# Interleaved state-space, delta-rule and feed-forward layers over eight sequences

A Trainium2 kernel in raw Bass, and a series of changes to it. Each change is traced through the code, then its result is given.

Each of eight sequences passes through a state-space layer, a feed-forward pass, a delta-rule attention layer and a final feed-forward pass. On each compute engine `window` merges an attention generator with a feed-forward generator: at every attention step it issues that step first and then the feed-forward slices below `done`, from a plan made by `spread`. TensorE writes feed-forward products to the four `F` banks and attention products to the four `Q` banks, which Activation and Vector read, while Pool forms the low parts of the hidden slices and the reciprocal roots. Semaphores wrapped in `Signal` carry counts per batch or per pass and order producers and consumers across engines. Inside the delta stage `Q[1]` holds the u and w products and the transpose of u, and `Q[2]` the output that `bn_stats` and `normed_o` read.

## The inputs

The reference program's inputs, by name, type and shape:

~~~text
L0_attn_a_x: float32 [8, 512, 256]
L0_attn_a_W_in: float32 [256, 1160]
L0_attn_a_W_out: float32 [512, 256]
L0_attn_a_dt_bias: float32 [8]
L0_attn_a_A_log: float32 [8]
L0_attn_a_D_skip: float32 [8]
L0_attn_a_norm_weight: float32 [512]
L0_attn_b_Wq: float32 [256, 256]
L0_attn_b_Wk: float32 [256, 256]
L0_attn_b_Wv: float32 [256, 256]
L0_attn_b_Wb: float32 [256, 8]
L0_attn_b_ln_w: float32 [256]
L0_attn_b_ln_b: float32 [256]
L0_ffn_w1_w: float32 [1024, 256]
L0_ffn_w1_s: float32 [1024]
L0_ffn_w2_w: float32 [1024, 256]
L0_ffn_w2_s: float32 [1024]
L0_ffn_h1_w: float32 [1024, 1024]
L0_ffn_h1_s: float32 [1024]
L0_ffn_h2_w: float32 [1024, 1024]
L0_ffn_h2_s: float32 [1024]
L0_ffn_w3_w: float32 [256, 1024]
L0_ffn_w3_s: float32 [256]
~~~

## The kernel

This version passes the check below. Parts that the changes do not touch are left out, as marked.

~~~python
from contextlib import ExitStack
import concourse.bass as bass
from concourse import mybir
F32 = mybir.dt.float32
F32R = mybir.dt.float32r
BF16 = mybir.dt.bfloat16
ALU = mybir.AluOpType
ACT = mybir.ActivationFunctionType
AX = mybir.AxisListType
P = 128
B, L, D = 8, 512, 256
NT = L // P
SLOTS = 3
EPS = 1e-5
H, HP, N = 8, 64, 64
DI = H * HP
PAIRS = 16
W_IN = 2 * DI + 2 * N + H
DH, HD = 8, 32
BLK = 32
NB = P // BLK
G = 2
W_QKVB = 3 * D + DH
HID = 1024
KT = HID // P
TOK = 256
UNITS = L // TOK
SLICES = KT + KT // 2 + KT // 2 + 1 + 1
HSLICES = KT + KT // 2 + KT // 2
SSM_STEPS = 8
D1_STEPS, SUB_STEPS, D2_STEPS = 5, BLK - 1, 2 * NB + 1
SUB0 = D1_STEPS * NT
D20 = SUB0 + SUB_STEPS + 2
U_AHEAD, WT_AHEAD = 3, 5
TAIL = 1.0
UNIT = [(1, 1.0)] * KT + [(0.5, 2.0)] * (2 * KT) + [(1, 0.5)] + [(0.5, 2.0)] * 2
D2_END = D20 + D2_STEPS * NT
SSM_END = SSM_STEPS * NT
def spread(shares, units):
    parts = UNIT * units
    total, whole = sum(c for _, c in parts), sum(shares)
    plan, spent, due, i = [], 0, 0, 0
    for share in shares:
        due += share * total / whole
        done = 0
        while i < len(parts) and spent + parts[i][1] / 2 <= due + 1e-6:
            done += parts[i][0]
            spent += parts[i][1]
            i += 1
        plan.append(done)
    plan[-1] += sum(p for p, _ in parts[i:])
    return plan
def shares(d1, inverse, gap, d2):
    return ([v * d1 / (11.8 * NT) for v in (2.8, 4, 2, 2, 1)] * NT + [inverse / 10]
            + [inverse * 0.9 / (SUB_STEPS - 1)] * (SUB_STEPS - 1) + [gap / 2] * 2 + [d2 / (D2_STEPS * NT)] * (D2_STEPS * NT))
def ssm_shares(whole):
    return [v * whole / (24.6 * NT) for v in (1, 5.9, 8.7, 3, 2, 3, 1, 0)] * NT
FIRST_PLAN = spread(ssm_shares(89), UNITS)
PEEL_PLAN = spread(shares(45, 15, 4, 20) + ssm_shares(49.5), 3)
BODY_PLAN = spread(shares(57, 22, 5, 25) + ssm_shares(69), 4)
LATE_PLAN = spread(shares(57, 22, 5, 49.5), 3)
LAST_PLAN = spread(shares(45, 12, 3, 29), 2)
PI = 3.141592653589793
TWO_PI_HI = 6.28125
TWO_PI_LO = 2 * PI - TWO_PI_HI
MAGIC = 1.5 * 2.0 ** 23
PI_SAFE = 3.1415925
FAR = 30000.0
class Signal:
    def __init__(self, handle, per_batch, credit=0):
        self.handle, self.per_batch, self.credit = handle, per_batch, credit
    def at(self, b, n):
        return b * self.per_batch + (n + self.credit)
class Own:
    def __init__(self, eng, sem):
        self.eng, self.sem, self.n = eng, sem, 0
    def restart(self):
        self.eng.sem_clear(self.sem)
        self.n = 0
# ... lines 80 to 83 left out
class Steps:
    def __init__(self, steps):
        self.steps = steps
        self.next = next(steps, None)
    def before(self, position):
        while self.next is not None and self.next < position:
            self.next = next(self.steps, None)
# ... lines 91 to 96 left out
def window(attention, ffn, plan):
    att, mlp, done = Steps(attention), Steps(ffn), 0
    for step, slices in enumerate(plan):
        att.before(step + 1)
        done += slices
        mlp.before(done)
    mlp.before(done + 1)
def alone(stage):
    for _ in stage:
        pass
def bcast(ap, axis, n):
    shape = list(ap.unsqueeze(axis).shape)
    shape[axis] = n
    return ap.unsqueeze(axis).broadcast_to(shape)
def hybrid_kernel(nc, x_in, w_in, w_out, dt_bias, a_log, d_skip, norm_w, wqkvb, ln_w, ln_b,
                  w1, w1s, w2, w2s, h1, h1s, h2, h2s, w3, w3s, a_scr, t_scr, out):
    with ExitStack() as ctx:
        def sb(name, shape, dt=F32):
            return ctx.enter_context(nc.sbuf_tensor(name, shape, dt))
        def sem(name):
            return ctx.enter_context(nc.semaphore(name))
# ... lines 118 to 170 left out
        with ExitStack() as ssm:
            def sa(name, shape, dt=F32):
                return ssm.enter_context(nc.sbuf_tensor(name, shape, dt))
# ... lines 174 to 210 left out
        with ExitStack() as dl:
            def sd(name, shape, dt=F32):
                return dl.enter_context(nc.sbuf_tensor(name, shape, dt))
# ... lines 214 to 226 left out
            with ExitStack() as d1:
                def s1_(name, shape):
                    return d1.enter_context(nc.sbuf_tensor(name, shape, F32))
# ... lines 230 to 238 left out
            with ExitStack() as d2:
                def s2_(name, shape):
                    return d2.enter_context(nc.sbuf_tensor(name, shape, F32))
                au = s2_("au", [P, BLK, BLK])
                prod = s2_("prod", [P, BLK * BLK // 4])
            with ExitStack() as d3:
                def s3_(name, shape):
                    return d3.enter_context(nc.sbuf_tensor(name, shape, F32))
                tbd = s3_("tbd", [P, DH, P])
                pbd = s3_("pbd", [P, DH, P])
                uT = s3_("uT", [P, G, P])
                tif = ti[:].rearrange("p j i -> p (j i)")
                u_sb = [s3_("u_sb", [P, DH, HD])[:], tif[:, 0:D].rearrange("p (h d) -> p h d", h=DH)]
                wT = [s3_("wT", [P, G, P])[:], tif[:, D:2 * D].rearrange("p (g n) -> p g n", g=G)]
                sbd = xTd
                on = xnd
        F = [ctx.enter_context(nc.psum_tensor(f"F{i}", [P, 512], F32)) for i in range(4)]
        Q = [ctx.enter_context(nc.psum_tensor(f"Q{i}", [P, 512], F32)) for i in range(4)]
# ... lines 257 to 333 left out
        d_pc = Signal(sem("d_pc"), NT)
        d_ast = Signal(sem("d_ast"), NT * NB * 16)
        d_aun = Signal(sem("d_aun"), 16)
        d_inv = Signal(sem("d_inv"), 1)
        d_tst = Signal(sem("d_tst"), 16)
        d_tbd = Signal(sem("d_tbd"), NT * NB * 16)
        d_pbd = Signal(sem("d_pbd"), NT)
        d_uwp = Signal(sem("d_uwp"), NT)
        d_uwc = Signal(sem("d_uwc"), NT)
        d_uTp = Signal(sem("d_uTp"), NT)
        d_ur = Signal(sem("d_ur"), NT)
        d_ws = Signal(sem("d_ws"), NT * NB)
        d_u = Signal(sem("d_u"), NT * NB)
        d_sp = Signal(sem("d_sp"), NT * NB)
        d_s = Signal(sem("d_s"), NT * NB)
        d_o = Signal(sem("d_o"), NT)
        d_ost = Signal(sem("d_ost"), NT)
        d_ors = Signal(sem("d_ors"), NT)
# ... lines 352 to 356 left out
        t_store = t_scr.rearrange("t c h j i -> (t c h) (j i)")
        t_load = t_scr.rearrange("t c h j i -> t c j h i")
        def uw_step(t):
            return D20 + D2_STEPS * (t - 1) + U_AHEAD if t else D20 - 2
        def wt_step(t):
            return D20 + D2_STEPS * (t - 1) + WT_AHEAD if t else D20 - 1
        def ws_rows(c, g):
            r = BLK * ((c + 1 + g) % 4)
            return slice(r, r + BLK)
        block = ctx.enter_context(nc.Block())
        def ffn_dst(j):
            if j < KT:
                return hA_hi[:, j:j + 1, :], hA_lo[:, j:j + 1, :], 1
            if j < KT + KT // 2:
                k = 2 * (j - KT)
                return hB_hi[:, k:k + 2, :], hB_lo[:, k:k + 2, :], 2
            k = 2 * (j - KT - KT // 2)
            return hA_hi[:, k:k + 2, :], hA_lo[:, k:k + 2, :], 2
        XT_SLICE, W3_SLICE = HSLICES, HSLICES + 1
        def bank_of(s):
            return F[(s + 1) % 4]
        @block.sync
        def _(sp):
# ... lines 380 to 388 left out
            def x_dram(ap, b):
                return ap[:, b] if isinstance(b, int) else ap[:, bass.ds(b, 1)].squeeze(1)
            def x_slot(b):
                return x_sb[:, b % SLOTS] if isinstance(b, int) else x_sb[:, bass.ds(sp.snap(b % SLOTS), 1)].squeeze(1)
            def load(b):
                sp.dma_start(x_slot(b), x_dram(x_v, b)).then_inc(x_loaded.handle, 16)
# ... lines 395 to 397 left out
            def delta(b, late=None):
                for t in range(NT):
                    sp.wait_ge(d_am.handle, d_am.at(b, t + 1))
                    for c in range(NB):
                        sp.dma_start(a_store[t, c], amv[BLK * c:BLK * (c + 1)]).then_inc(d_ast.handle, 16)
                sp.wait_ge(d_ast.handle, d_ast.at(b, NT * NB * 16))
                sp.dma_start(au[:].rearrange("p i j -> p (i j)"), a_load).then_inc(d_aun.handle, 16)
                sp.wait_ge(d_inv.handle, d_inv.at(b, 1))
# ... lines 406 to 434 left out
        def _(pool):
# ... lines 436 to 461 left out
            for dst, src in ((w1_sb, w1), (w2_sb, w2), (h1_sb, h1), (h2_sb, h2), (w3_sb, w3)):
                pool.dma_start(dst[:], src.rearrange("(k p) o -> p k o", p=P)).then_inc(wr_dma, 16)
            def rsqrt(ready, value, dst, var, src, done):
                pool.wait_ge(ready.handle, value)
                pool.sem_inc(pool_gate, 1)
                own(pool.tensor_scalar(var, src, EPS, None, ALU.add))
                pool.tensor_tensor(dst, var, neg_half[:, 0:dst.shape[1]], ALU.pow).then_inc(done.handle, 1)
            def rsqrt_delta(b, u):
                s = slice(2 * u, 2 * u + 2)
                rsqrt(d_stats, d_stats.at(b, u + 1), drstd[:, s], in_ve[:, s], in_mv[:, s, 1], d_rstd)
            def rsqrt_ssm(b):
                rsqrt(a_stats, a_stats.at(b, 1), rstd[:], ve[:], mv[:, :, 1], a_rstd)
            def rsqrt_ffn(p, u, half):
                s = slice(2 * u, 2 * u + 2)
                rsqrt(f_stats, f_stats.at(p, u + 1), frstd2[:, half, s], fve[:, s], fmv2[:, half, s, 1], f_rstd)
            def ffn(p, b, final, units=range(UNITS)):
                for u in units:
                    for j in range(HSLICES):
                        yield u * SLICES + j + TAIL
                        n = u * HSLICES + j
                        if j < KT:
                            pool.wait_ge(f_hi.handle, f_hi.at(p, u * KT + j + 1))
                        else:
                            pool.wait_ge(f_hiA.handle, f_hiA.at(p, u * KT + j - KT + 1))
                        hi, lo, w = ffn_dst(j)
                        pool.tensor_tensor(lo, hid[:, n % 2, 0:w, :], hi.bitcast(F32),
                                           ALU.subtract).then_inc(f_lo.handle, 1)
                    yield u * SLICES + W3_SLICE + TAIL
                    if not final:
                        rsqrt_delta(b, u)
            def ssm_stage(b, p):
                yield 0
                own(pool.memset(hst[:], 0.0))
                own(pool.memset(phase[:], 0.0))
                pool.sem_inc(a_clear.handle, 1)
                for t in range(NT):
                    yield SSM_STEPS * t + 2
                    pool.wait_ge(a_zx.handle, a_zx.at(b, t + 1))
                    pool.wait_ge(a_sumc.handle, a_sumc.at(b, t + 1))
                    pool.tensor_tensor(xdt[:], xs[:], bcast(dta[:, 0, :], 2, HP), ALU.mult)
                    pool.tensor_tensor(xD[:], xs[:], bcast(d_row[:], 2, HP), ALU.mult)
                    pool.wait_ge(a_dec.handle, a_dec.at(b, t + 1))
                    own(pool.tensor_tensor(wrow[:], decays[:, 2, :], dta[:, 0, :], ALU.mult))
                    pool.tensor_tensor(wx[:], xs[:], bcast(wrow[:], 2, HP), ALU.mult).then_inc(a_wx.handle, 1)
                    yield SSM_STEPS * t + 5
                    pool.wait_ge(a_ysq.handle, a_ysq.at(b, t + 1))
                    pool.sem_inc(pool_gate, 1)
                    own(pool.tensor_scalar(yve[:], yss[:], 1.0 / DI, EPS, ALU.mult, ALU.add))
                    pool.tensor_tensor(yrstd[:], yve[:], neg_half[:, 0:1], ALU.pow).then_inc(a_yr.handle, 1)
                    yield SSM_STEPS * t + 7
                    if t % 2:
                        rsqrt_ffn(p, t // 2, 0)
            def delta_stage(b, p, next_ssm=True):
# ... lines 515 to 520 left out
                for t in range(NT):
# ... lines 522 to 524 left out
                    pool.wait_ge(d_beta.handle, d_beta.at(b, t + 1))
                    pool.tensor_tensor(bmask[:], bcast(smask[:], 1, DH), bcast(beta, 2, BLK),
                                       ALU.mult).then_inc(d_bm.handle, 1)
                yield SUB0 + SUB_STEPS - 1
                pool.wait_ge(d_inv.handle, d_inv.at(b, 1))
                pool.sem_inc(pool_gate, 1)
                own(pool.memset(tbd[:], 0.0))
                own(pool.memset(sbd[:], 0.0))
                own(pool.memset(pbd[:], 0.0))
                pool.sem_inc(d_clear.handle, 1)
                for t in range(NT):
                    yield D20 + D2_STEPS * t
                    if t:
                        pool.wait_ge(d_o.handle, d_o.at(b, t))
                        pool.sem_inc(pool_gate, 1)
                    own(pool.memset(pool_pad[:], 0.0))
                    for c in range(NB):
                        s = slice(BLK * c, BLK * (c + 1))
                        own(pool.tensor_copy(pbd[s, :, s], pc[s, t]))
                    pool.sem_inc(d_pbd.handle, 1)
                    if t == 2:
                        rsqrt_ffn(p, 0, 1)
                    yield D20 + D2_STEPS * t + D2_STEPS - 1
                    if t == NT - 1 and next_ssm:
                        rsqrt_ssm(b + 2)
                    rsqrt(d_ost, d_ost.at(b, t + 1), drs[:], dve_[:], dmv[:, 1:2], d_ors)
                rsqrt_ffn(p, 1, 1)
            own.restart()
# ... lines 553 to 560 left out
            def rest(b):
                return (ffn(2 * b - 2, b - 2, True, units=(1,)), SLICES, SLICES)
# ... lines 563 to 572 left out
        def _(act):
# ... lines 574 to 578 left out
            def xt_high(p, s):
                act.wait_ge(f_ps.handle, f_ps.at(p, s + 1))
                act.copy(xf_hi[:].rearrange("p t k n -> p (t k n)"), bank_of(s)[:]).then_inc(f_xhi.handle, 1)
            def ffn(p, b, more=True, units=range(UNITS)):
                for u in units:
                    s0 = u * SLICES
                    for j in range(HSLICES):
                        n = u * HSLICES + j
                        s = s0 + j
                        yield s + TAIL
                        act.wait_ge(f_ps.handle, f_ps.at(p, s + 1))
                        act.wait_ge(f_lo.handle, f_lo.at(p, n - 1))
                        ps = bank_of(s)
                        if j < KT:
                            act.activation(gate[:, n % 2, :], ps[:, 0:TOK], ACT.Silu,
                                           scale=s1_sb[:, j:j + 1]).then_inc(f_act.handle, 1)
                            continue
                        scales, k = (sh1_sb, 2 * (j - KT)) if j < KT + KT // 2 else (sh2_sb, 2 * (j - KT - KT // 2))
                        act.activation(hid[:, n % 2, 0, :], ps[:, 0:TOK], ACT.Gelu, scale=scales[:, k:k + 1])
                        own(act.activation(hid[:, n % 2, 1, :], ps[:, TOK:2 * TOK], ACT.Gelu,
                                           scale=scales[:, k + 1:k + 2]))
                        act.sem_inc(f_freeA.handle, 1)
                        act.copy(ffn_dst(j)[0], hid[:, n % 2]).then_inc(f_hiA.handle, 1)
                    yield s0 + XT_SLICE + TAIL
                    if u + 1 < UNITS or more:
                        xt_high(p, s0 + XT_SLICE)
            def ssm_stage(b, p):
                for t in range(NT):
                    yield SSM_STEPS * t
                    act.wait_ge(a_xTp.handle, a_xTp.at(b, t + 1))
                    act.copy(xT[:].rearrange("p k n -> p (k n)"), Q[0][:, 0:D]).then_inc(a_xT.handle, 1)
                    yield SSM_STEPS * t + 1
                    nc.scalar.preload_act_table_set("natural_log_exp_and_others")
                    act.wait_ge(a_dtv.handle, a_dtv.at(b, t + 1))
                    own(act.activation(dtab[:], dtv[:], ACT.Abs))
                    own(act.activation(dte[:], dtab[:], ACT.Exp, scale=-1.0))
                    act.activation(dtl[:], dte[:], ACT.Ln, bias=1.0).then_inc(a_soft.handle, 1)
                    act.copy(bc[:].rearrange("p k n -> p (k n)"), Q[3][:, 0:2 * N])
                    act.copy(xs[:].rearrange("p k n -> p (k n)"), Q[2][:])
                    own(act.activation(sz[:], Q[1][:], ACT.Silu))
                    act.sem_inc(a_zx.handle, 1)
                    act.copy(hat[:, :, :, 2 * PAIRS:N], bcast(bc[:, :, 2 * PAIRS:N], 2, H)).then_inc(a_flat.handle, 1)
                    yield SSM_STEPS * t + 2
                    act.wait_ge(a_ang.handle, a_ang.at(b, t + 1))
                    own(act.activation(anga[:], angr[:], ACT.Abs))
                    act.activation(sinT[:], angr[:], ACT.Sin)
                    act.activation(cosT[:], anga[:], ACT.Sin, scale=-1.0, bias=half_pi[:]).then_inc(a_trig.handle, 1)
                    nc.scalar.preload_act_table_set("natural_log_exp_and_others")
                    act.activation(decays[:].rearrange("p k h -> p (k h)"), sums[:, 16:40], ACT.Exp,
                                   scale=-1.0).then_inc(a_dec.handle, 1)
                    act.wait_ge(a_segp.handle, a_segp.at(b, t + 1))
                    act.activation(seg[:, 0:4, :].rearrange("p h t -> p (h t)"), Q[1][:], ACT.Exp, scale=-1.0)
                    act.activation(seg[:, 4:8, :].rearrange("p h t -> p (h t)"), Q[2][:], ACT.Exp,
                                   scale=-1.0).then_inc(a_exp.handle, 1)
                    yield SSM_STEPS * t + 3
                    act.wait_ge(a_hatT.handle, a_hatT.at(b, t + 1))
                    act.copy(bT[:].rearrange("p k n -> p (k n)"), Q[3][:]).then_inc(a_bT.handle, 1)
                    yield SSM_STEPS * t + 5
                    act.wait_ge(a_yv.handle, a_yv.at(b, t + 1))
                    act.activation(yT[:].rearrange("p k n -> p (k n)"), y[:].rearrange("p h d -> p (h d)"),
                                   ACT.Square, accum_out=yss[:]).then_inc(a_ysq.handle, 1)
                    yield SSM_STEPS * t + 6
                    act.wait_ge(a_ysq.handle, a_ysq.at(b, t + 1))
                    act.wait_ge(a_yTp.handle, a_yTp.at(b, t + 1))
                    act.copy(yT[:].rearrange("p k n -> p (k n)"), Q[3][:]).then_inc(a_yT.handle, 1)
            def pads(g, t):
                for h in range(2):
                    s = slice(HD * h, HD * (h + 1))
                    act.copy(kqpad[s, 0, h, :], kT[s, g])
                    last = act.copy(kqpad[s, 1, h, :], qT[s, t, g])
                return last
            def delta_stage(b, p, next_ssm=True):
                for t in range(NT):
                    yield D1_STEPS * t
                    act.wait_ge(d_xTp.handle, d_xTp.at(b, t + 1))
                    act.copy(xTd[:].rearrange("p k n -> p (k n)"), Q[0][:, 0:D]).then_inc(d_xT.handle, 1)
                    yield D1_STEPS * t + 1
                    act.wait_ge(d_proj.handle, d_proj.at(b, t + 1))
                    act.activation(ksq[:].rearrange("p h d -> p (h d)"), Q[1][:, D:2 * D], ACT.Square)
                    act.copy(k_sb[:].rearrange("p h d -> p (h d)"), Q[1][:, D:2 * D])
                    act.activation(sig[:], Q[2][:, 0:D + DH], ACT.Tanh, scale=0.5).then_inc(d_qkv.handle, 1)
                    if t:
                        act.wait_ge(d_ast.handle, d_ast.at(b, t * NB * 16))
                    act.copy(q_sb[:], Q[1][:, 0:D]).then_inc(d_q.handle, 1)
                    yield D1_STEPS * t + 2
                    act.wait_ge(d_kqT.handle, d_kqT.at(b, t + 1))
                    act.copy(qT[:, t].rearrange("p g n -> p (g n)"), Q[3][:, 0:D])
                    own(act.copy(kT[:].rearrange("p g n -> p (g n)"), Q[3][:, D:2 * D]))
                    act.sem_inc(d_kqc.handle, 1)
                    pads(0, t).then_inc(d_padA.handle, 1)
                    yield D1_STEPS * t + 3
                    act.wait_ge(d_gram.handle, d_gram.at(b, 2 * t + 1))
                    pads(1, t).then_inc(d_pad2A.handle, 1)
                for t in range(NT):
                    yield uw_step(t)
                    act.wait_ge(d_uwp.handle, d_uwp.at(b, t + 1))
                    act.copy(wT[t % 2].rearrange("p g n -> p (g n)"), Q[1][:, 0:D])
                    act.copy(uT[:].rearrange("p g n -> p (g n)"), Q[1][:, D:2 * D]).then_inc(d_uwc.handle, 1)
                    yield wt_step(t)
                    act.wait_ge(d_uTp.handle, d_uTp.at(b, t + 1))
                    act.copy(u_sb[t % 2].rearrange("p h d -> p (h d)"), Q[1][:, 0:D]).then_inc(d_ur.handle, 1)
            own.restart()
            alone(ssm_stage(0, 0))
            xt_high(0, -1)
            window(ssm_stage(1, 1), ffn(0, 0), FIRST_PLAN)
            def attention(b):
                return joined((delta_stage(b - 1, 2 * b), 0, D2_END), (ssm_stage(b + 1, 2 * b + 1), 0, SSM_END))
            def fresh(b):
                return [(ffn(2 * b - 1, b), 0, 2 * SLICES), (ffn(2 * b, b - 1, units=(0,)), 0, SLICES)]
            def rest(b):
                return (ffn(2 * b - 2, b - 2, units=(1,)), SLICES, SLICES)
            window(attention(1), joined(*fresh(1)), PEEL_PLAN)
            with act.Fori(2, B - 1) as b:
# ... lines 692 to 699 left out
        def _(dve):
# ... lines 701 to 707 left out
            def x_slot(b):
                if isinstance(b, int):
                    return x_sb[:, b % SLOTS]
                return x_sb[:, bass.ds(dve.snap(b % SLOTS), 1)].squeeze(1)
            def ssm_stats(b):
                dve.wait_ge(x_loaded.handle, x_loaded.at(b, 16))
                x = x_slot(b)
                for t in range(NT):
                    last = dve.bn_stats(bst[:, t, :], x[:, t, :])
                own(last)
                for t in range(NT):
                    last = dve.bn_aggr(mv[:, t, :], bst[:, t, :])
                last.then_inc(a_stats.handle, 1)
            def unit_stats(x, t, means, done):
                for i in range(2):
                    last = dve.bn_stats(fbst[:, i, :], x[:, t + i, :])
                own(last)
                for i in range(2):
                    last = dve.bn_aggr(means[:, t + i, :], fbst[:, i, :])
                last.then_inc(done.handle, 1)
            def normed(dst, x, t, mean, dev):
                return dve.tensor_scalar(dst, x[:, t, :], mean[:, t, 0:1], dev[:, t:t + 1],
# ... lines 730 to 736 left out
            def norm_unit(p, x, u, half):
                dve.wait_ge(f_rstd.handle, f_rstd.at(p, u + 1))
                normed(xnf[:, 0, :], x, 2 * u, fmv2[:, half], frstd2[:, half])
                normed(xnf[:, 1, :], x, 2 * u + 1, fmv2[:, half], frstd2[:, half]).then_inc(f_xn.handle, 1)
            def xt_low(p, s, p_to, u):
                dve.wait_ge(f_xhi.handle, f_xhi.at(p_to, u + 1))
                dve.tensor_tensor(xf_lo[:].rearrange("p t k n -> p (t k n)"), bank_of(s)[:],
                                  xf_hi[:].rearrange("p t k n -> p (t k n)").bitcast(F32),
                                  ALU.subtract).then_inc(f_xlo.handle, 1)
                dve.wait_ge(f_xlo.handle, f_xlo.at(p_to, u + 1))
                dve.sem_inc(f_freeV.handle, 1)
            def ffn(p, b, final, b_next=None, half_next=0, units=range(UNITS)):
                x = x_slot(b)
                for u in units:
                    s0 = u * SLICES
                    for j in range(HSLICES):
                        n = u * HSLICES + j
                        s = s0 + j
                        yield s + TAIL
                        if j < KT:
                            dve.wait_ge(f_act.handle, f_act.at(p, u * KT + j + 1))
                            dve.wait_ge(f_lo.handle, f_lo.at(p, n - 1))
                            own(dve.scalar_tensor_tensor(hid[:, n % 2, 0, :], bank_of(s)[:, TOK:2 * TOK],
                                                         s2_sb[:, j:j + 1], gate[:, n % 2, :],
                                                         ALU.mult, ALU.mult))
                            dve.sem_inc(f_freeV.handle, 1)
                            dve.tensor_copy(ffn_dst(j)[0], hid[:, n % 2, 0:1, :]).then_inc(f_hi.handle, 1)
                        if j == HSLICES - 2:
                            if u + 1 < UNITS:
                                norm_unit(p, x, u + 1, 1 if final else 0)
                            elif b_next is not None:
                                norm_unit(p + 1, x_slot(b_next), 0, half_next)
                    s = s0 + XT_SLICE
                    yield s + TAIL
                    if u + 1 < UNITS:
                        xt_low(p, s, p, u + 1)
                    elif b_next is not None:
                        xt_low(p, s, p + 1, 0)
                    else:
                        dve.sem_inc(f_freeV.handle, 1)
                    s = s0 + W3_SLICE
                    yield s + TAIL
                    dve.wait_ge(f_ps.handle, f_ps.at(p, s + 1))
                    o = bank_of(s)[:].rearrange("p (t d) -> p t d", t=2)
                    own(dve.tensor_tensor(hid[:, 0], o, bcast(w3s_row[:], 1, 2), ALU.mult))
                    dve.sem_inc(f_freeV.handle, 1)
                    xu = x[:, 2 * u:2 * u + 2, :]
                    own(dve.tensor_tensor(xu, xu, hid[:, 0], ALU.add))
                    if not final:
                        unit_stats(x, 2 * u, in_mv, d_stats)
                    if final and u == UNITS - 1:
                        dve.sem_inc(x_final.handle, 1)
            def ssm_stage(b, p, next_delta=None):
                yield 0
                x = x_slot(b)
                for t in range(NT):
# ... lines 793 to 826 left out
                    dve.tensor_tensor(rot[:, :, :, 0], r1, r2, ALU.add)
                    dve.tensor_tensor(rot[:, :, :, 1], r3, r4, ALU.subtract).then_inc(a_hat.handle, 1)
                    yield SSM_STEPS * t + 3
                    dve.wait_ge(a_hatT.handle, a_hatT.at(b, t + 1))
# ... lines 831 to 866 left out
            def pads(g, t):
                for h in range(2, 4):
                    s = slice(HD * h, HD * (h + 1))
                    dve.tensor_copy(kqpad[s, 0, h, :], kT[s, g])
                    last = dve.tensor_copy(kqpad[s, 1, h, :], qT[s, t, g])
                return last
            def delta_stage(b, p, next_ssm=True):
# ... lines 874 to 910 left out
                for j in range(BLK - 1):
                    yield SUB0 + j
                    if j == 0:
                        dve.wait_ge(d_aun.handle, d_aun.at(b, 16))
                    below = BLK - 1 - j
                    pr = prod[:, 0:(j + 1) * below].rearrange("p (c i) -> p c i", c=j + 1)
                    rest = ti[:, 0:j + 1, j + 1:BLK]
                    own(dve.tensor_tensor(pr, bcast(ti[:, 0:j + 1, j], 2, below),
                                          bcast(au[:, j + 1:BLK, j], 1, j + 1), ALU.mult))
                    own(dve.tensor_tensor(rest, rest, pr, ALU.subtract))
                dve.sem_inc(d_inv.handle, 1)
                def normed_o(t):
                    dve.wait_ge(d_ors.handle, d_ors.at(b, t + 1))
                    own(dve.tensor_scalar(on[:], Q[2][:, 0:D], dmv[:, 0:1], drs[:], ALU.subtract, ALU.mult))
                    dve.sem_inc(d_done.handle, 1)
                    own(dve.tensor_tensor(on[:], on[:], lnw_row[:], ALU.mult))
                    own(dve.tensor_tensor(on[:], on[:], lnb_row[:], ALU.add))
                    own(dve.tensor_tensor(x[:, t, :], x[:, t, :], on[:], ALU.add))
                    if t % 2:
                        unit_stats(x, t - 1, fmv2[:, 1], f_stats)
                for t in range(NT):
                    for c in range(NB):
                        n = t * NB + c
                        s = slice(BLK * c, BLK * (c + 1))
                        yield D20 + D2_STEPS * t + 2 * c
                        if c == 0:
                            if t == 0:
                                dve.wait_ge(d_clear.handle, d_clear.at(b, 2))
                            dve.wait_ge(d_ur.handle, d_ur.at(b, t + 1))
                        dve.wait_ge(d_ws.handle, d_ws.at(b, n + 1))
                        for g in range(G):
# ... lines 942 to 948 left out
                        dve.wait_ge(d_sp.handle, d_sp.at(b, n + 1))
                        dve.tensor_tensor(sbd[:].rearrange("p g (h d) -> p g h d", h=4),
                                          bcast(Q[3][:, 0:G * HD].rearrange("p (g d) -> p g d", g=G), 2, 4),
                                          bcast(bcast(bdmask[:], 2, HD), 1, G), ALU.mult).then_inc(d_s.handle, 1)
                    yield D20 + D2_STEPS * t + D2_STEPS - 1
                    if t == NT - 1 and next_ssm:
                        ssm_stats(b + 2)
                    dve.wait_ge(d_o.handle, d_o.at(b, t + 1))
                    own(dve.bn_stats(dbst[:], Q[2][:, 0:D]))
                    dve.bn_aggr(dmv[:], dbst[:]).then_inc(d_ost.handle, 1)
                normed_o(NT - 1)
                if next_ssm:
                    first_ssm(b + 2)
            own.restart()
            ssm_stats(0)
# ... lines 964 to 990 left out
        def _(pe):
# ... lines 992 to 994 left out
            def bank(p, s):
                before = s - 4
                if before >= -1 or not isinstance(p, int) or p:
# ... lines 998 to 1004 left out
                    else:
                        done = j + 1 if j < KT else KT + 1 + j - XT_SLICE
                        pe.wait_ge(f_freeV.handle, f_freeV.at(p, u * (KT + 2) + done))
                return bank_of(s)
            def xt(p, s, p_to, u):
                pe.wait_ge(f_xn.handle, f_xn.at(p_to, u + 1))
                ps = bank(p, s)
                for t in range(2):
                    for k in range(2):
                        o = (2 * t + k) * P
                        last = pe.transpose(ps[:, o:o + P], xnf[:, t, k * P:(k + 1) * P], ident[:])
                last.then_inc(f_ps.handle, 1)
            def ffn(p, b, more=True, units=range(UNITS)):
                for u in units:
                    s0 = u * SLICES
                    n0 = u * HSLICES
                    for j in range(KT):
                        yield s0 + j
                        if j == 0:
                            pe.wait_ge(f_xlo.handle, f_xlo.at(p, u + 1))
                        ps = bank(p, s0 + j)
                        for i, w in enumerate((w1_sb, w2_sb)):
                            for k in range(2):
                                for part in (xf_hi, xf_lo):
                                    last = pe.matmul(ps[:, i * TOK:(i + 1) * TOK].rearrange("p (t n) -> p t n", t=2),
                                                     w[:, k, j * P:(j + 1) * P], part[:, :, k, :],
                                                     start=(k == 0 and part is xf_hi), stop=(k == 1 and part is xf_lo))
                        last.then_inc(f_ps.handle, 1)
                    for layer, (w, src) in enumerate(((h1_sb, (hA_hi, hA_lo)), (h2_sb, (hB_hi, hB_lo)))):
                        for j in range(KT // 2):
                            s = s0 + KT + layer * (KT // 2) + j
                            yield s
                            ps = bank(p, s)
                            for ks in (range(KT - 2), range(KT - 2, KT)):
                                for i in range(2):
                                    o = (2 * j + i) * P
                                    for k in ks:
                                        if j == 0 and i == 0:
                                            done = k + 1 if layer == 0 else KT + k // 2 + 1
                                            pe.wait_ge(f_lo.handle, f_lo.at(p, n0 + done))
                                        for part in src:
                                            last = pe.matmul(ps[:, i * TOK:(i + 1) * TOK], w[:, k, o:o + P],
                                                             part[:, k, :], start=(i == 0 and k == 0 and part is src[0]),
                                                             stop=(i == 1 and k == KT - 1 and part is src[1]),
                                                             skip_group_check=True)
                                    if ks.start == 0 and i == 0:
                                        yield s + 0.5
                            last.then_inc(f_ps.handle, 1)
                    yield s0 + XT_SLICE
                    if u + 1 < UNITS:
                        xt(p, s0 + XT_SLICE, p, u + 1)
                    elif more:
                        xt(p, s0 + XT_SLICE, p + 1, 0)
                    yield s0 + W3_SLICE
                    ps = bank(p, s0 + W3_SLICE)
                    for t in range(2):
                        if t:
                            yield s0 + W3_SLICE + 0.5
                        for k in range(KT):
                            if t == 0:
                                pe.wait_ge(f_lo.handle, f_lo.at(p, n0 + KT + KT // 2 + k // 2 + 1))
                            for part in (hA_hi, hA_lo):
                                last = pe.matmul(ps[:, t * D:(t + 1) * D], part[:, k, t * P:(t + 1) * P], w3_sb[:, k, :],
                                                 start=(k == 0 and part is hA_hi), stop=(k == KT - 1 and part is hA_lo))
                    last.then_inc(f_ps.handle, 1 if u + 1 < UNITS or more else 2)
# ... lines 1070 to 1145 left out
            def delta_stage(b, p, next_ssm=True):
# ... lines 1147 to 1179 left out
                                             start=True, stop=True)
                        last.then_inc(d_gram.handle, 1)
                def form_uw(t):
                    pe.wait_ge(d_tbd.handle, d_tbd.at(b, (t + 1) * NB * 16))
                    if t:
                        pe.wait_ge(d_ur.handle, d_ur.at(b, t))
                    for i in range(2):
                        for h in range(DH):
                            r = slice(HD * (h % 4), HD * (h % 4 + 1))
                            o = (2 * i + h // 4) * P
                            last = pe.matmul(Q[1][r, o:o + P], uw[:, t, h, 1 - i, :], tbd[:, h, :],
                                             start=True, stop=True)
                    last.then_inc(d_uwp.handle, 1)
                def transpose_u(t):
                    pe.wait_ge(d_uwc.handle, d_uwc.at(b, t + 1))
                    for g in range(G):
                        last = pe.transpose(Q[1][:, g * P:(g + 1) * P], uT[:, g, :], ident[:])
                    last.then_inc(d_uTp.handle, 1)
                def query(t, c):
                    s = slice(BLK * c, BLK * (c + 1))
                    for g in range(G):
                        pe.matmul(Q[2][s, g * P:(g + 1) * P], qT[:, t, g, s], sbd[:, g, :],
                                  start=(g == 0), stop=False, skip_group_check=True)
                yield uw_step(0)
                form_uw(0)
                yield wt_step(0)
                transpose_u(0)
                for t in range(NT):
                    for c in range(NB):
                        n = t * NB + c
                        s = slice(BLK * c, BLK * (c + 1))
                        step = D20 + D2_STEPS * t + 2 * c
                        yield step
                        if c == 0:
                            pe.wait_ge(d_ur.handle, d_ur.at(b, t + 1))
                        if n:
                            pe.wait_ge(d_s.handle, d_s.at(b, n))
                        for g in range(G):
                            last = pe.matmul(Q[0][ws_rows(c, g), g * P:(g + 1) * P], wT[t % 2][:, g, s], sbd[:, g, :],
                                             start=True, stop=True)
                        last.then_inc(d_ws.handle, 1)
                        if c:
                            query(t, c)
                        yield step + 1
                        if c == 0:
                            if t:
                                pe.wait_ge(d_done.handle, d_done.at(b, t))
                            query(t, c)
                        pe.wait_ge(d_u.handle, d_u.at(b, n + 1))
                        pe.sem_inc(pe_gate, 1)
                        for h in range(DH):
                            r = slice(HD * (h % 4), HD * (h % 4 + 1))
                            g = h // 4
                            last = pe.matmul(Q[3][r, g * HD:(g + 1) * HD], kn[s, t, h, :], u_sb[t % 2][s, h, :],
                                             start=(n == 0 and g == 0), stop=(n == NT * NB - 1),
                                             skip_group_check=True)
                        last.then_inc(d_sp.handle, 1)
                        if t + 1 < NT:
                            if step + 1 == uw_step(t + 1):
                                form_uw(t + 1)
                            if step + 1 == wt_step(t + 1):
                                transpose_u(t + 1)
                    yield D20 + D2_STEPS * t + D2_STEPS - 1
                    pe.wait_ge(d_pbd.handle, d_pbd.at(b, t + 1))
                    for h in range(DH):
                        last = pe.matmul(Q[2][:, h * HD:(h + 1) * HD], pbd[:, h, :], u_sb[t % 2][:, h, :],
                                         start=False, stop=True, skip_group_check=True)
                    last.then_inc(d_o.handle, 1)
            alone(ssm_stage(0, 0))
            xt(0, -1, 0, 0)
            pe.wait_ge(wr_dma, 16 * 5)
            pe.wait_ge(wd_dma, 16)
            window(ssm_stage(1, 1), ffn(0, 0), FIRST_PLAN)
# ... lines 1253 to 1265 left out
def kernel(**inputs):
# ... lines 1267 to 1270 left out
    def flat(v):
        return np.ascontiguousarray(v)
    def column(v, k):
        return flat(v.reshape(k, P).T)
# ... lines 1275 to 1297 left out
    args = [nc.dram_tensor(f"{k}_dram", v.shape, F32, kind="ExternalInput").ap() for k, v in arrays.items()]
    a_scr = nc.dram_tensor("a_scr", (NT, NB, DH, BLK, BLK), F32, kind="Internal").ap()
    t_scr = nc.dram_tensor("t_scr", (NT, NB, DH, BLK, BLK), F32, kind="Internal").ap()
    out = nc.dram_tensor("out_dram", (B * L, D), F32, kind="ExternalOutput").ap()
# ... lines 1302 to 1305 left out
~~~

## The check

Each version is built for the chip and then run in the instruction-level simulator with its race detector on. The run must end, and the outputs must be finite and agree with the reference within bounds. A version can fail by a data race (a PSUM bank conflict among them), a semaphore race, a deadlock, NaN or inf, wrong values, a read of memory that it has not written, or a refusal by the build. The simulator fills memory that was never written with NaN and refuses most reads of bytes that still belong to an earlier tile.

## Change 1, to the kernel above

~~~diff
--- before.py
+++ after.py
@@ -32,7 +32,6 @@
 SUB0 = D1_STEPS * NT
 D20 = SUB0 + SUB_STEPS + 2
 U_AHEAD, WT_AHEAD = 3, 5
-TAIL = 1.0
 UNIT = [(1, 1.0)] * KT + [(0.5, 2.0)] * (2 * KT) + [(1, 0.5)] + [(0.5, 2.0)] * 2
 D2_END = D20 + D2_STEPS * NT
 SSM_END = SSM_STEPS * NT
@@ -57,8 +56,8 @@
     return [v * whole / (24.6 * NT) for v in (1, 5.9, 8.7, 3, 2, 3, 1, 0)] * NT
 FIRST_PLAN = spread(ssm_shares(89), UNITS)
 PEEL_PLAN = spread(shares(45, 15, 4, 20) + ssm_shares(49.5), 3)
-BODY_PLAN = spread(shares(57, 22, 5, 25) + ssm_shares(69), 4)
-LATE_PLAN = spread(shares(57, 22, 5, 49.5), 3)
+BODY_PLAN = spread(shares(52.5, 28, 4, 20) + ssm_shares(73.5), 4)
+LATE_PLAN = spread(shares(52.5, 28, 4, 49), 3)
 LAST_PLAN = spread(shares(45, 12, 3, 29), 2)
 PI = 3.141592653589793
 TWO_PI_HI = 6.28125
@@ -100,7 +99,6 @@
         att.before(step + 1)
         done += slices
         mlp.before(done)
-    mlp.before(done + 1)
 def alone(stage):
     for _ in stage:
         pass
@@ -477,7 +475,7 @@
             def ffn(p, b, final, units=range(UNITS)):
                 for u in units:
                     for j in range(HSLICES):
-                        yield u * SLICES + j + TAIL
+                        yield u * SLICES + j + 0.5
                         n = u * HSLICES + j
                         if j < KT:
                             pool.wait_ge(f_hi.handle, f_hi.at(p, u * KT + j + 1))
@@ -486,7 +484,7 @@
                         hi, lo, w = ffn_dst(j)
                         pool.tensor_tensor(lo, hid[:, n % 2, 0:w, :], hi.bitcast(F32),
                                            ALU.subtract).then_inc(f_lo.handle, 1)
-                    yield u * SLICES + W3_SLICE + TAIL
+                    yield u * SLICES + W3_SLICE + 0.5
                     if not final:
                         rsqrt_delta(b, u)
             def ssm_stage(b, p):
@@ -585,7 +583,7 @@
                     for j in range(HSLICES):
                         n = u * HSLICES + j
                         s = s0 + j
-                        yield s + TAIL
+                        yield s + 0.5
                         act.wait_ge(f_ps.handle, f_ps.at(p, s + 1))
                         act.wait_ge(f_lo.handle, f_lo.at(p, n - 1))
                         ps = bank_of(s)
@@ -599,7 +597,7 @@
                                            scale=scales[:, k + 1:k + 2]))
                         act.sem_inc(f_freeA.handle, 1)
                         act.copy(ffn_dst(j)[0], hid[:, n % 2]).then_inc(f_hiA.handle, 1)
-                    yield s0 + XT_SLICE + TAIL
+                    yield s0 + XT_SLICE + 0.5
                     if u + 1 < UNITS or more:
                         xt_high(p, s0 + XT_SLICE)
             def ssm_stage(b, p):
@@ -752,7 +750,7 @@
                     for j in range(HSLICES):
                         n = u * HSLICES + j
                         s = s0 + j
-                        yield s + TAIL
+                        yield s + 0.5
                         if j < KT:
                             dve.wait_ge(f_act.handle, f_act.at(p, u * KT + j + 1))
                             dve.wait_ge(f_lo.handle, f_lo.at(p, n - 1))
@@ -767,7 +765,7 @@
                             elif b_next is not None:
                                 norm_unit(p + 1, x_slot(b_next), 0, half_next)
                     s = s0 + XT_SLICE
-                    yield s + TAIL
+                    yield s + 0.5
                     if u + 1 < UNITS:
                         xt_low(p, s, p, u + 1)
                     elif b_next is not None:
@@ -775,7 +773,7 @@
                     else:
                         dve.sem_inc(f_freeV.handle, 1)
                     s = s0 + W3_SLICE
-                    yield s + TAIL
+                    yield s + 0.5
                     dve.wait_ge(f_ps.handle, f_ps.at(p, s + 1))
                     o = bank_of(s)[:].rearrange("p (t d) -> p t d", t=2)
                     own(dve.tensor_tensor(hid[:, 0], o, bcast(w3s_row[:], 1, 2), ALU.mult))
@@ -954,7 +952,7 @@
                     if t == NT - 1 and next_ssm:
                         ssm_stats(b + 2)
                     dve.wait_ge(d_o.handle, d_o.at(b, t + 1))
-                    own(dve.bn_stats(dbst[:], Q[2][:, 0:D]))
+                    own(dve.bn_stats(dbst[:], Q[1][:, 0:D]))
                     dve.bn_aggr(dmv[:], dbst[:]).then_inc(d_ost.handle, 1)
                 normed_o(NT - 1)
                 if next_ssm:
@@ -1183,6 +1181,8 @@
                     pe.wait_ge(d_tbd.handle, d_tbd.at(b, (t + 1) * NB * 16))
                     if t:
                         pe.wait_ge(d_ur.handle, d_ur.at(b, t))
+                    if t > 1:
+                        pe.wait_ge(d_done.handle, d_done.at(b, t - 1))
                     for i in range(2):
                         for h in range(DH):
                             r = slice(HD * (h % 4), HD * (h % 4 + 1))
@@ -1198,8 +1198,9 @@
                 def query(t, c):
                     s = slice(BLK * c, BLK * (c + 1))
                     for g in range(G):
-                        pe.matmul(Q[2][s, g * P:(g + 1) * P], qT[:, t, g, s], sbd[:, g, :],
-                                  start=(g == 0), stop=False, skip_group_check=True)
+                        o = g * P + BLK * c
+                        pe.matmul(Q[2][:, o:o + BLK], sbd[:, g, :], qT[:, t, g, s],
+                                  start=(c == 0 and g == 0), stop=False, skip_group_check=True)
                 yield uw_step(0)
                 form_uw(0)
                 yield wt_step(0)
~~~

The change moves the feed-forward tails to half a slice, drops the closing `mlp.before(done + 1)`, reweights two plans, transposes the output of `query`, points `bn_stats` at `Q[1]` and adds a `d_done` wait to `form_uw`. Two things are to be checked: whether `query` and the `pbd` matmul lay out `Q[2]` alike, and whether `bn_stats` and `normed_o` read the same output.

`query` now takes `sbd[:, g, :]` as stationary operand, so `Q[2][:, o:o + BLK]` has features on partitions and tokens on columns. The `pbd` product still writes `Q[2][:, h * HD:(h + 1) * HD]` with tokens on partitions. The layouts differ and the sums would be wrong, but values are compared only once the run has ended.

`bn_stats` reads `Q[1][:, 0:D]`, while the product and `normed_o` use `Q[2]`. Take tile 0. At `D20 + 5` TensorE issues `transpose_u(1)`, which raises `d_uTp` to 2. Activation then copies `Q[1][:, 0:D]` into `u_sb[1]` and raises `d_ur` to 2. TensorE meanwhile goes on through block 3 to the `pbd` product, which raises `d_o` to 1 and releases `bn_stats`. TensorE's wait for `d_ur` 2 stands at `c == 0` of tile 1, after that increment; Vector's stands there too, after `bn_stats`.

So `d_o` at 1 does not cover Activation's copy, and both engines may read the single bank `Q[1]` at once. The Trainium skill's PSUM page counts two reads in one bank and quadrant as a collision: a data race.

Verdict: it fails with a data race.

Result: the version failed with a data race.

~~~text
PsumBankConflict: PSUM bank conflict (core 0): DVE READ(Q1) and the earlier Activation READ(Q1) both use PSUM bank 5, partitions 0-31, and nothing orders them: the earlier instruction is Activation instruction #320 and engine DVE is only synchronized with Activation instructions through #319. Two engines may not access one 2048-byte PSUM bank within the same 32-partition quadrant at the same time, reads included and whether or not their bytes overlap (here partitions 0-127 on Activation and 0-127 on DVE): the bank is one single-ported RAM per partition and the hardware does not arbitrate. On trn2 the NEFF runs to completion and NRT reports TRAINIUM_NC_ERROR_TYPE_PSUM_COLLISION (NRT_EXEC_COMPLETED_WITH_ERR, code 1004), a colliding read can return corrupted data and a colliding Activation or DVE write is mostly dropped; measured for every pairing of a PE write, an Activation read or write and a DVE read or write in one block, clean across quadrants and across banks. Order the two with a semaphore wait, or put them on different banks. (neuron-cc's scheduler fences such pairs, in a pass concourse does not run; Tile serializes the accesses to each PSUM bank.)
[cut]
~~~

## Change 2, to the kernel above

This one passes the check and is taken as given; a later change starts from it.

~~~diff
--- before.py
+++ after.py
@@ -100,7 +100,6 @@
         att.before(step + 1)
         done += slices
         mlp.before(done)
-    mlp.before(done + 1)
 def alone(stage):
     for _ in stage:
         pass
@@ -477,7 +476,7 @@
             def ffn(p, b, final, units=range(UNITS)):
                 for u in units:
                     for j in range(HSLICES):
-                        yield u * SLICES + j + TAIL
+                        yield u * SLICES + j + 0.5
                         n = u * HSLICES + j
                         if j < KT:
                             pool.wait_ge(f_hi.handle, f_hi.at(p, u * KT + j + 1))
@@ -486,7 +485,7 @@
                         hi, lo, w = ffn_dst(j)
                         pool.tensor_tensor(lo, hid[:, n % 2, 0:w, :], hi.bitcast(F32),
                                            ALU.subtract).then_inc(f_lo.handle, 1)
-                    yield u * SLICES + W3_SLICE + TAIL
+                    yield u * SLICES + W3_SLICE + 0.5
                     if not final:
                         rsqrt_delta(b, u)
             def ssm_stage(b, p):
@@ -585,7 +584,7 @@
                     for j in range(HSLICES):
                         n = u * HSLICES + j
                         s = s0 + j
-                        yield s + TAIL
+                        yield s + 0.5
                         act.wait_ge(f_ps.handle, f_ps.at(p, s + 1))
                         act.wait_ge(f_lo.handle, f_lo.at(p, n - 1))
                         ps = bank_of(s)
@@ -599,7 +598,7 @@
                                            scale=scales[:, k + 1:k + 2]))
                         act.sem_inc(f_freeA.handle, 1)
                         act.copy(ffn_dst(j)[0], hid[:, n % 2]).then_inc(f_hiA.handle, 1)
-                    yield s0 + XT_SLICE + TAIL
+                    yield s0 + XT_SLICE + 0.5
                     if u + 1 < UNITS or more:
                         xt_high(p, s0 + XT_SLICE)
             def ssm_stage(b, p):
@@ -752,7 +751,7 @@
                     for j in range(HSLICES):
                         n = u * HSLICES + j
                         s = s0 + j
-                        yield s + TAIL
+                        yield s + 0.5
                         if j < KT:
                             dve.wait_ge(f_act.handle, f_act.at(p, u * KT + j + 1))
                             dve.wait_ge(f_lo.handle, f_lo.at(p, n - 1))
@@ -767,7 +766,7 @@
                             elif b_next is not None:
                                 norm_unit(p + 1, x_slot(b_next), 0, half_next)
                     s = s0 + XT_SLICE
-                    yield s + TAIL
+                    yield s + 0.5
                     if u + 1 < UNITS:
                         xt_low(p, s, p, u + 1)
                     elif b_next is not None:
@@ -775,7 +774,7 @@
                     else:
                         dve.sem_inc(f_freeV.handle, 1)
                     s = s0 + W3_SLICE
-                    yield s + TAIL
+                    yield s + 0.5
                     dve.wait_ge(f_ps.handle, f_ps.at(p, s + 1))
                     o = bank_of(s)[:].rearrange("p (t d) -> p t d", t=2)
                     own(dve.tensor_tensor(hid[:, 0], o, bcast(w3s_row[:], 1, 2), ALU.mult))
~~~

## Change 3, on top of change 2

~~~diff
--- before.py
+++ after.py
@@ -32,7 +32,6 @@
 SUB0 = D1_STEPS * NT
 D20 = SUB0 + SUB_STEPS + 2
 U_AHEAD, WT_AHEAD = 3, 5
-TAIL = 1.0
 UNIT = [(1, 1.0)] * KT + [(0.5, 2.0)] * (2 * KT) + [(1, 0.5)] + [(0.5, 2.0)] * 2
 D2_END = D20 + D2_STEPS * NT
 SSM_END = SSM_STEPS * NT
@@ -57,8 +56,8 @@
     return [v * whole / (24.6 * NT) for v in (1, 5.9, 8.7, 3, 2, 3, 1, 0)] * NT
 FIRST_PLAN = spread(ssm_shares(89), UNITS)
 PEEL_PLAN = spread(shares(45, 15, 4, 20) + ssm_shares(49.5), 3)
-BODY_PLAN = spread(shares(57, 22, 5, 25) + ssm_shares(69), 4)
-LATE_PLAN = spread(shares(57, 22, 5, 49.5), 3)
+BODY_PLAN = spread(shares(52.5, 28, 4, 20) + ssm_shares(73.5), 4)
+LATE_PLAN = spread(shares(52.5, 28, 4, 49), 3)
 LAST_PLAN = spread(shares(45, 12, 3, 29), 2)
 PI = 3.141592653589793
 TWO_PI_HI = 6.28125
~~~

The change deletes the constant `TAIL` and reweights the attention shares from which `BODY_PLAN` and `LATE_PLAN` are spread. Two things are to be checked: whether no remaining line reads `TAIL`, and whether under the new plans `normed_o` and `rsqrt_ffn` come early enough in their engines' orders for the `f_rstd` wait in `norm_unit` to be met.

The kernel reads `TAIL` on seven printed lines: two in Pool's `ffn`, two in Activation's and three in Vector's. In the version it starts from, all seven say `+ 0.5`, and no printed yield of TensorE's names it. The deleted name has no printed reader left.

The new shares sum to 178 and 133.5, which are four and three units of 44.5, so `due` is simply the running sum of shares. `rest(b)` holds one unit and pass 2b - 1 two, so `norm_unit` for the delta pass stands at 14.5 of the third unit. That needs `due` of 89 + 35 = 124. In `LATE_PLAN` `due` is 84.5 entering `D20` and gains 49/36 a step: 123.97 after 29 steps, 125.33 after 30, hence step `D20 + 29`. In `BODY_PLAN` it is 104.5 at `D2_END`, so the call falls among the SSM steps.

Pool's `rsqrt_ffn(p, 0, 1)` is at `D20 + 18`. `normed_o(1)` precedes Vector's `d_sp` wait for block 8, because TensorE raises that count only past `d_done` 2 at `D20 + 19`. Both precede the `f_rstd` wait, and it is met.

Verdict: it passes the check.

Result: the version passed the check.

## Change 4, to the kernel above

~~~diff
--- before.py
+++ after.py
@@ -57,8 +57,8 @@
     return [v * whole / (24.6 * NT) for v in (1, 5.9, 8.7, 3, 2, 3, 1, 0)] * NT
 FIRST_PLAN = spread(ssm_shares(89), UNITS)
 PEEL_PLAN = spread(shares(45, 15, 4, 20) + ssm_shares(49.5), 3)
-BODY_PLAN = spread(shares(57, 22, 5, 25) + ssm_shares(69), 4)
-LATE_PLAN = spread(shares(57, 22, 5, 49.5), 3)
+BODY_PLAN = spread(shares(52.5, 28, 4, 20) + ssm_shares(73.5), 4)
+LATE_PLAN = spread(shares(52.5, 28, 4, 49), 3)
 LAST_PLAN = spread(shares(45, 12, 3, 29), 2)
 PI = 3.141592653589793
 TWO_PI_HI = 6.28125
~~~

The change reweights the attention shares behind `BODY_PLAN` and `LATE_PLAN`, so feed-forward slices fall at other attention steps, with tails still placed by `TAIL`. Two things are to be checked: whether each `f_rstd` wait in `norm_unit` follows the `normed_o` that feeds it in Vector's order, and whether the five engines' interleavings under the new plans leave no cycle of waits.

With `TAIL` at 1.0 the `norm_unit` of slice 14 sits at 15, so `done` must reach 15.5. For the delta pass this is the third unit, after the one unit of `rest(b)` and the first of pass 2b - 1, and it needs `due` of 89 + 37 = 126. `LATE_PLAN` holds 84.5 entering `D20` and gains 49/36 a step: 125.33 after 30 steps, 126.69 after 31, so step `D20 + 30`. `BODY_PLAN` holds only 104.5 at `D2_END`. TensorE passes `d_done` 2 at `D20 + 19` before raising the `d_sp` of block 8 that Vector awaits, so `normed_o(1)` comes ahead of both places.

Within feed-forward the positions are untouched: TensorE needs `n0 + 8` at s0 + 8.5, given at s0 + 8; `n0 + 16` at s0 + 17, given at s0 + 16; `f_xlo` at s0 + 18, given at s0 + 17. In the other direction, `ssm_stats` waits on `x_loaded` at `D20 + 35`, while `BODY_PLAN` reaches the first unit's `x_final` at `due` 45, attention step 16. The closing `mlp.before(done + 1)` issues the tails at 18k. The waits form no cycle.

Verdict: it passes the check.

Result: the version passed the check.

## Change 5, to the kernel above

~~~diff
--- before.py
+++ after.py
@@ -245,7 +245,7 @@
                 def s3_(name, shape):
                     return d3.enter_context(nc.sbuf_tensor(name, shape, F32))
                 tbd = s3_("tbd", [P, DH, P])
-                pbd = s3_("pbd", [P, DH, P])
+                oT = s3_("oT", [P, G, P])
                 uT = s3_("uT", [P, G, P])
                 tif = ti[:].rearrange("p j i -> p (j i)")
                 u_sb = [s3_("u_sb", [P, DH, HD])[:], tif[:, 0:D].rearrange("p (h d) -> p h d", h=DH)]
@@ -337,7 +337,8 @@
         d_inv = Signal(sem("d_inv"), 1)
         d_tst = Signal(sem("d_tst"), 16)
         d_tbd = Signal(sem("d_tbd"), NT * NB * 16)
-        d_pbd = Signal(sem("d_pbd"), NT)
+        d_oTp = Signal(sem("d_oTp"), NT)
+        d_oT = Signal(sem("d_oT"), NT)
         d_uwp = Signal(sem("d_uwp"), NT)
         d_uwc = Signal(sem("d_uwc"), NT)
         d_uTp = Signal(sem("d_uTp"), NT)
@@ -360,6 +361,8 @@
             return D20 + D2_STEPS * (t - 1) + U_AHEAD if t else D20 - 2
         def wt_step(t):
             return D20 + D2_STEPS * (t - 1) + WT_AHEAD if t else D20 - 1
+        def ot_step(t):
+            return D20 + D2_STEPS * t + 2 * NB - 1
         def ws_rows(c, g):
             r = BLK * ((c + 1 + g) % 4)
             return slice(r, r + BLK)
@@ -530,18 +533,9 @@
                 pool.sem_inc(pool_gate, 1)
                 own(pool.memset(tbd[:], 0.0))
                 own(pool.memset(sbd[:], 0.0))
-                own(pool.memset(pbd[:], 0.0))
                 pool.sem_inc(d_clear.handle, 1)
                 for t in range(NT):
                     yield D20 + D2_STEPS * t
-                    if t:
-                        pool.wait_ge(d_o.handle, d_o.at(b, t))
-                        pool.sem_inc(pool_gate, 1)
-                    own(pool.memset(pool_pad[:], 0.0))
-                    for c in range(NB):
-                        s = slice(BLK * c, BLK * (c + 1))
-                        own(pool.tensor_copy(pbd[s, :, s], pc[s, t]))
-                    pool.sem_inc(d_pbd.handle, 1)
                     if t == 2:
                         rsqrt_ffn(p, 0, 1)
                     yield D20 + D2_STEPS * t + D2_STEPS - 1
@@ -669,6 +663,9 @@
                     yield D1_STEPS * t + 3
                     act.wait_ge(d_gram.handle, d_gram.at(b, 2 * t + 1))
                     pads(1, t).then_inc(d_pad2A.handle, 1)
+                def copy_o(t):
+                    act.wait_ge(d_oTp.handle, d_oTp.at(b, t + 1))
+                    act.copy(oT[:].rearrange("p g n -> p (g n)"), Q[2][:, 0:D]).then_inc(d_oT.handle, 1)
                 for t in range(NT):
                     yield uw_step(t)
                     act.wait_ge(d_uwp.handle, d_uwp.at(b, t + 1))
@@ -677,6 +674,11 @@
                     yield wt_step(t)
                     act.wait_ge(d_uTp.handle, d_uTp.at(b, t + 1))
                     act.copy(u_sb[t % 2].rearrange("p h d -> p (h d)"), Q[1][:, 0:D]).then_inc(d_ur.handle, 1)
+                    if t:
+                        yield ot_step(t - 1)
+                        copy_o(t - 1)
+                yield ot_step(NT - 1)
+                copy_o(NT - 1)
             own.restart()
             alone(ssm_stage(0, 0))
             xt_high(0, -1)
@@ -921,7 +923,7 @@
                 dve.sem_inc(d_inv.handle, 1)
                 def normed_o(t):
                     dve.wait_ge(d_ors.handle, d_ors.at(b, t + 1))
-                    own(dve.tensor_scalar(on[:], Q[2][:, 0:D], dmv[:, 0:1], drs[:], ALU.subtract, ALU.mult))
+                    own(dve.tensor_scalar(on[:], Q[1][:, 0:D], dmv[:, 0:1], drs[:], ALU.subtract, ALU.mult))
                     dve.sem_inc(d_done.handle, 1)
                     own(dve.tensor_tensor(on[:], on[:], lnw_row[:], ALU.mult))
                     own(dve.tensor_tensor(on[:], on[:], lnb_row[:], ALU.add))
@@ -1223,7 +1225,7 @@
                         yield step + 1
                         if c == 0:
                             if t:
-                                pe.wait_ge(d_done.handle, d_done.at(b, t))
+                                pe.wait_ge(d_oT.handle, d_oT.at(b, t))
                             query(t, c)
                         pe.wait_ge(d_u.handle, d_u.at(b, n + 1))
                         pe.sem_inc(pe_gate, 1)
@@ -1234,16 +1236,24 @@
                                              start=(n == 0 and g == 0), stop=(n == NT * NB - 1),
                                              skip_group_check=True)
                         last.then_inc(d_sp.handle, 1)
+                        for h in range(DH):
+                            r = slice(HD * (h % 4), HD * (h % 4 + 1))
+                            o = h // 4 * P + BLK * c
+                            last = pe.matmul(Q[2][r, o:o + BLK], u_sb[t % 2][s, h, :], pc[s, t, h, :],
+                                             start=False, stop=True, skip_group_check=True)
+                        if c == NB - 1:
+                            last.then_inc(d_oTp.handle, 1)
                         if t + 1 < NT:
                             if step + 1 == uw_step(t + 1):
                                 form_uw(t + 1)
                             if step + 1 == wt_step(t + 1):
                                 transpose_u(t + 1)
                     yield D20 + D2_STEPS * t + D2_STEPS - 1
-                    pe.wait_ge(d_pbd.handle, d_pbd.at(b, t + 1))
-                    for h in range(DH):
-                        last = pe.matmul(Q[2][:, h * HD:(h + 1) * HD], pbd[:, h, :], u_sb[t % 2][:, h, :],
-                                         start=False, stop=True, skip_group_check=True)
+                    pe.wait_ge(d_oT.handle, d_oT.at(b, t + 1))
+                    if t + 1 < NT:
+                        pe.wait_ge(d_ur.handle, d_ur.at(b, t + 2))
+                    for g in range(G):
+                        last = pe.transpose(Q[1][:, g * P:(g + 1) * P], oT[:, g, :], ident[:])
                     last.then_inc(d_o.handle, 1)
             alone(ssm_stage(0, 0))
             xt(0, -1, 0, 0)
~~~

The change replaces the `pbd` product with per-block matmuls of `u_sb` and `pc` into `Q[2]`, copied to `oT` and transposed into `Q[1]`, where `normed_o` now reads. Two things are to be checked: whether `query` and the new matmuls give `Q[2]` the same layout, and whether `bn_stats` takes its statistics from the values that `normed_o` normalizes.

`query` takes `qT[:, t, g, s]` as stationary operand and writes `Q[2][s, g * P:(g + 1) * P]`: tokens on partitions, features on columns. The new product takes `u_sb[t % 2][s, h, :]` and writes `Q[2][r, o:o + BLK]`: features on partitions, tokens on columns. The layouts differ and would spoil the sums, yet values are compared only after the run.

`bn_stats` still reads `Q[2][:, 0:D]`, whereas `normed_o` reads the transposed `Q[1]`, so the statistics come from other values. The read is also unguarded. For tile 0 TensorE transposes into `Q[1]` and raises `d_o` to 1, which releases `bn_stats`. TensorE goes on to tile 1: it waits for `d_ur` 2 from Activation, for `d_s` 4, which Vector raises at block 3 ahead of `bn_stats`, and for `d_oT` 1, already waited for before the transposes. Then `query(1, 0)` writes rows 0 to 31 of `Q[2]`; the `d_u` wait stands behind it.

TensorE may therefore write the bank while Vector reads the same quadrant, which the Trainium skill's PSUM page names a collision. This data race is met before any wrong value.

Verdict: it fails with a data race.

Result: the version failed with a data race.

~~~text
PsumBankConflict: PSUM bank conflict (core 0): DVE READ(Q2) and the earlier PE WRITE(Q2) both use PSUM bank 6, partitions 0-31, and nothing orders them: the earlier instruction is PE instruction #2022 and engine DVE is only synchronized with PE instructions through #2006. Two engines may not access one 2048-byte PSUM bank within the same 32-partition quadrant at the same time, reads included and whether or not their bytes overlap (here partitions 0-31 on PE and 0-127 on DVE): the bank is one single-ported RAM per partition and the hardware does not arbitrate. On trn2 the NEFF runs to completion and NRT reports TRAINIUM_NC_ERROR_TYPE_PSUM_COLLISION (NRT_EXEC_COMPLETED_WITH_ERR, code 1004), a colliding read can return corrupted data and a colliding Activation or DVE write is mostly dropped; measured for every pairing of a PE write, an Activation read or write and a DVE read or write in one block, clean across quadrants and across banks. Order the two with a semaphore wait, or put them on different banks. (neuron-cc's scheduler fences such pairs, in a pass concourse does not run; Tile serializes the accesses to each PSUM bank.)
[cut]
~~~

## Change 6, to the kernel above

~~~diff
--- before.py
+++ after.py
@@ -245,7 +245,7 @@
                 def s3_(name, shape):
                     return d3.enter_context(nc.sbuf_tensor(name, shape, F32))
                 tbd = s3_("tbd", [P, DH, P])
-                pbd = s3_("pbd", [P, DH, P])
+                oT = s3_("oT", [P, G, P])
                 uT = s3_("uT", [P, G, P])
                 tif = ti[:].rearrange("p j i -> p (j i)")
                 u_sb = [s3_("u_sb", [P, DH, HD])[:], tif[:, 0:D].rearrange("p (h d) -> p h d", h=DH)]
@@ -337,7 +337,8 @@
         d_inv = Signal(sem("d_inv"), 1)
         d_tst = Signal(sem("d_tst"), 16)
         d_tbd = Signal(sem("d_tbd"), NT * NB * 16)
-        d_pbd = Signal(sem("d_pbd"), NT)
+        d_oTp = Signal(sem("d_oTp"), NT)
+        d_oT = Signal(sem("d_oT"), NT)
         d_uwp = Signal(sem("d_uwp"), NT)
         d_uwc = Signal(sem("d_uwc"), NT)
         d_uTp = Signal(sem("d_uTp"), NT)
@@ -360,6 +361,8 @@
             return D20 + D2_STEPS * (t - 1) + U_AHEAD if t else D20 - 2
         def wt_step(t):
             return D20 + D2_STEPS * (t - 1) + WT_AHEAD if t else D20 - 1
+        def ot_step(t):
+            return D20 + D2_STEPS * t + 2 * NB - 1
         def ws_rows(c, g):
             r = BLK * ((c + 1 + g) % 4)
             return slice(r, r + BLK)
@@ -530,18 +533,9 @@
                 pool.sem_inc(pool_gate, 1)
                 own(pool.memset(tbd[:], 0.0))
                 own(pool.memset(sbd[:], 0.0))
-                own(pool.memset(pbd[:], 0.0))
                 pool.sem_inc(d_clear.handle, 1)
                 for t in range(NT):
                     yield D20 + D2_STEPS * t
-                    if t:
-                        pool.wait_ge(d_o.handle, d_o.at(b, t))
-                        pool.sem_inc(pool_gate, 1)
-                    own(pool.memset(pool_pad[:], 0.0))
-                    for c in range(NB):
-                        s = slice(BLK * c, BLK * (c + 1))
-                        own(pool.tensor_copy(pbd[s, :, s], pc[s, t]))
-                    pool.sem_inc(d_pbd.handle, 1)
                     if t == 2:
                         rsqrt_ffn(p, 0, 1)
                     yield D20 + D2_STEPS * t + D2_STEPS - 1
@@ -669,6 +663,9 @@
                     yield D1_STEPS * t + 3
                     act.wait_ge(d_gram.handle, d_gram.at(b, 2 * t + 1))
                     pads(1, t).then_inc(d_pad2A.handle, 1)
+                def copy_o(t):
+                    act.wait_ge(d_oTp.handle, d_oTp.at(b, t + 1))
+                    act.copy(oT[:].rearrange("p g n -> p (g n)"), Q[2][:, 0:D]).then_inc(d_oT.handle, 1)
                 for t in range(NT):
                     yield uw_step(t)
                     act.wait_ge(d_uwp.handle, d_uwp.at(b, t + 1))
@@ -677,6 +674,11 @@
                     yield wt_step(t)
                     act.wait_ge(d_uTp.handle, d_uTp.at(b, t + 1))
                     act.copy(u_sb[t % 2].rearrange("p h d -> p (h d)"), Q[1][:, 0:D]).then_inc(d_ur.handle, 1)
+                    if t:
+                        yield ot_step(t - 1)
+                        copy_o(t - 1)
+                yield ot_step(NT - 1)
+                copy_o(NT - 1)
             own.restart()
             alone(ssm_stage(0, 0))
             xt_high(0, -1)
@@ -921,7 +923,7 @@
                 dve.sem_inc(d_inv.handle, 1)
                 def normed_o(t):
                     dve.wait_ge(d_ors.handle, d_ors.at(b, t + 1))
-                    own(dve.tensor_scalar(on[:], Q[2][:, 0:D], dmv[:, 0:1], drs[:], ALU.subtract, ALU.mult))
+                    own(dve.tensor_scalar(on[:], Q[1][:, 0:D], dmv[:, 0:1], drs[:], ALU.subtract, ALU.mult))
                     dve.sem_inc(d_done.handle, 1)
                     own(dve.tensor_tensor(on[:], on[:], lnw_row[:], ALU.mult))
                     own(dve.tensor_tensor(on[:], on[:], lnb_row[:], ALU.add))
@@ -954,7 +956,7 @@
                     if t == NT - 1 and next_ssm:
                         ssm_stats(b + 2)
                     dve.wait_ge(d_o.handle, d_o.at(b, t + 1))
-                    own(dve.bn_stats(dbst[:], Q[2][:, 0:D]))
+                    own(dve.bn_stats(dbst[:], Q[1][:, 0:D]))
                     dve.bn_aggr(dmv[:], dbst[:]).then_inc(d_ost.handle, 1)
                 normed_o(NT - 1)
                 if next_ssm:
@@ -1223,7 +1225,7 @@
                         yield step + 1
                         if c == 0:
                             if t:
-                                pe.wait_ge(d_done.handle, d_done.at(b, t))
+                                pe.wait_ge(d_oT.handle, d_oT.at(b, t))
                             query(t, c)
                         pe.wait_ge(d_u.handle, d_u.at(b, n + 1))
                         pe.sem_inc(pe_gate, 1)
@@ -1234,16 +1236,24 @@
                                              start=(n == 0 and g == 0), stop=(n == NT * NB - 1),
                                              skip_group_check=True)
                         last.then_inc(d_sp.handle, 1)
+                        for h in range(DH):
+                            r = slice(HD * (h % 4), HD * (h % 4 + 1))
+                            o = h // 4 * P + BLK * c
+                            last = pe.matmul(Q[2][r, o:o + BLK], u_sb[t % 2][s, h, :], pc[s, t, h, :],
+                                             start=False, stop=True, skip_group_check=True)
+                        if c == NB - 1:
+                            last.then_inc(d_oTp.handle, 1)
                         if t + 1 < NT:
                             if step + 1 == uw_step(t + 1):
                                 form_uw(t + 1)
                             if step + 1 == wt_step(t + 1):
                                 transpose_u(t + 1)
                     yield D20 + D2_STEPS * t + D2_STEPS - 1
-                    pe.wait_ge(d_pbd.handle, d_pbd.at(b, t + 1))
-                    for h in range(DH):
-                        last = pe.matmul(Q[2][:, h * HD:(h + 1) * HD], pbd[:, h, :], u_sb[t % 2][:, h, :],
-                                         start=False, stop=True, skip_group_check=True)
+                    pe.wait_ge(d_oT.handle, d_oT.at(b, t + 1))
+                    if t + 1 < NT:
+                        pe.wait_ge(d_ur.handle, d_ur.at(b, t + 2))
+                    for g in range(G):
+                        last = pe.transpose(Q[1][:, g * P:(g + 1) * P], oT[:, g, :], ident[:])
                     last.then_inc(d_o.handle, 1)
             alone(ssm_stage(0, 0))
             xt(0, -1, 0, 0)
~~~

The change replaces the `pbd` product with per-block matmuls of `u_sb` and `pc` into `Q[2]`, copied to `oT` and transposed into `Q[1]`, where `bn_stats` and `normed_o` now read. Two things are to be checked: whether `query` and the new matmuls give `Q[2]` the same layout, and whether `normed_o` has read `Q[1]` before a later `form_uw` writes it.

`query` writes `Q[2][s, g * P:(g + 1) * P]` from stationary `qT[:, t, g, s]`: tokens on partitions, features on columns. The new product writes `Q[2][r, o:o + BLK]` from stationary `u_sb[t % 2][s, h, :]`: features on partitions, tokens on columns. `copy_o` and the transposes turn every 128 by 128 block, which suits the product but leaves `query`'s part with token and feature exchanged. Partial sums are lost too. Block 0's heads 1 and 5 fill rows 32 to 63; then `query(t, 1)` starts with `start=(g == 0)` on those rows. By the Trainium skill's PSUM page this clears the written bits of that bank and quadrant, so both of its matmuls overwrite.

`normed_o(t)` reads `Q[1]`, and `form_uw(t + 2)` writes it at block 1 of tile t + 1. In the original kernel TensorE raises the `d_sp` of that tile's block 0 only past `d_done` t + 1, so `normed_o(t)` precedes Vector's wait for it and the `d_s` that follows. TensorE waits for that `d_s` before block 1. This order holds, so the run ends with finite but wrong values.

Verdict: it gives wrong values.

Result: the version gave wrong values.

~~~text
output 0 (8, 512, 256): relative error 9.046e-01 (under 2e-2 is asked for); farthest at (5, 0, 100): 3.077981948852539 for -10.096199035644531
~~~
